# A change to a kernel

A Trainium2 kernel in Tile for eight cores. Each change is traced through the code before it is run; then its result is given, and at the end why.

## The inputs

From the reference program:

~~~python
kernel_name = 'mk_adj_resnorm_d2_adj_512_871908'
def setup_float32(seed: int = 0):
    np.random.seed(seed)
    _w = jnp.asarray
    def _rec_inputs():
        import jax
        import jax.numpy as jnp
        _gk = jax.random.key(0)
        x = -0.001547 + 1.001 * jax.random.normal(jax.random.fold_in(_gk, 1), (128, 128, 512), jnp.float32)
        _a = jax.random.bernoulli(jax.random.fold_in(_gk, 2), 0.0625, (128, 128))
        _a = jnp.logical_or(_a, jnp.swapaxes(_a, -1, -2))
        _a = jnp.logical_or(_a, jnp.eye(128, dtype=bool))
        _af = _a.astype(jnp.float32)
        _af = _af * jax.random.uniform(jax.random.fold_in(_gk, 3), (128, 128), jnp.float32, 0.05, 0.237401)
        adj = _af
        return x, adj
    x, adj = _rec_inputs()
    def _L0_gnn_setup():
        import jax, jax.numpy as jnp
        import numpy as np
        key = jax.random.key(0)
        k1, k2, k3, k4 = jax.random.split(key, 4)
        B, D, N = (4, 128, 512)
        scale = 1.0 / np.sqrt(2 * D)
        x = jax.random.normal(k1, (B, D, N), dtype=jnp.float32)
        W1 = jax.random.normal(k2, (D, D), dtype=jnp.float32) * scale
        W2 = jax.random.normal(k3, (D, D), dtype=jnp.float32) * scale
        b = jax.random.normal(k4, (D,), dtype=jnp.float32) * scale
        return {'x': x, 'W1': W1, 'W2': W2, 'b': b}
    _L0_gnn_all = _L0_gnn_setup()
    _L0_gnn_in = {k: v for k, v in _L0_gnn_all.items() if k in ('b', )}
    del _L0_gnn_all
    def _L1_gnn_setup():
        import jax, jax.numpy as jnp
        import numpy as np
        B, N, D, H = (16, 1025, 512, 8)
        LN_EPS = 1e-05
        def _make_mask(key, n):
            n_proto = n - 1
            adj = jax.random.bernoulli(key, 0.03, (n_proto, n_proto)).astype(jnp.float32)
            adj = jnp.clip(adj + adj.T + jnp.eye(n_proto, dtype=jnp.float32), 0.0, 1.0)
            mask = jnp.zeros((n, n), dtype=jnp.float32)
            mask = mask.at[0, :].set(1.0).at[:, 0].set(1.0)
            mask = mask.at[1:, 1:].set(adj)
            return mask
        key = jax.random.key(0)
        ks = jax.random.split(key, 7)
        s = 1.0 / np.sqrt(D)
        return {'x': jax.random.normal(ks[0], (B, N, D), dtype=jnp.float32), 'w_qkv': jax.random.uniform(ks[1], (D, 3 * D), dtype=jnp.float32, minval=-s, maxval=s), 'w_proj': jax.random.uniform(ks[2], (D, D), dtype=jnp.float32, minval=-s, maxval=s), 'b_proj': jnp.zeros((D,), dtype=jnp.float32), 'ln_gamma': jnp.ones((D,), dtype=jnp.float32), 'ln_beta': jnp.zeros((D,), dtype=jnp.float32), 'attn_mask': _make_mask(ks[3], N)}
    _L1_gnn_all = _L1_gnn_setup()
    _L1_gnn_in = {k: v for k, v in _L1_gnn_all.items() if k in ('w_qkv', 'w_proj', 'b_proj', 'ln_gamma', 'ln_beta', )}
    del _L1_gnn_all
    return {
        "x": x,
        "adj": adj,
        "L0_gnn_b": _L0_gnn_in["b"],
        "L1_gnn_w_qkv": _L1_gnn_in["w_qkv"],
        "L1_gnn_w_proj": _L1_gnn_in["w_proj"],
        "L1_gnn_b_proj": _L1_gnn_in["b_proj"],
        "L1_gnn_ln_gamma": _L1_gnn_in["ln_gamma"],
        "L1_gnn_ln_beta": _L1_gnn_in["ln_beta"],
    }
def setup_inputs():
    return {k: jnp.asarray(v).astype(jnp.bfloat16) for k, v in setup_float32(0).items()}
~~~

## The kernel

This version passes the check below.

~~~python
from concourse import bass, mybir
from concourse.libnrt import PhysicalAddress, get_dma_mask_from_physical, logical_to_physical_core_id
BF = mybir.dt.bfloat16
F32 = mybir.dt.float32
ALU = mybir.AluOpType
ACTF = mybir.ActivationFunctionType
AX = mybir.AxisListType
PSUM = mybir.dt.float32
N_ARMS = 128
NB = 16
EPS = 1e-5
CHUNKS = [4, 4, 4, 2, 1, 1]
def input_shard_spec():
    return {"x": (("core_a", "core_b", "hbm"), None, None)}
def route(arm, frm, to):
    base = arm.logical - arm.logical % 8
    node = arm.pa.node_id % 2
    s = logical_to_physical_core_id(base + frm, node)
    t = logical_to_physical_core_id(base + to, node)
    return PhysicalAddress.from_phys(t), get_dma_mask_from_physical(s, t)
def kernel(tc, ins, outs):
    from contextlib import ExitStack
    nc = tc.nc
    out = outs[0]
    ET = mybir.EngineType
    x = ins["x"]
    with ExitStack() as es:
        cpool = es.enter_context(tc.sbuf_pool(name="const", bufs=1))
        rpool = es.enter_context(tc.sbuf_pool(name="recv", bufs=1))
        sb = es.enter_context(tc.sbuf_pool(name="sb", bufs=2))
        sm = es.enter_context(tc.sbuf_pool(name="sm", bufs=4))
        pmm = es.enter_context(tc.psum_pool(name="pmm", bufs=4))
        patt = es.enter_context(tc.psum_pool(name="patt", bufs=2))
        dpool = es.enter_context(tc.tile_pool(name="dram", bufs=1, space=bass.MemoryType.DRAM))
        recv = [
            (dpool.tile([7, 128, n, 512], BF, name=f"recv{c}") if c < 2
             else rpool.tile([128, 7, n, 512], BF, name=f"recv{c}"))
            for c, n in enumerate(CHUNKS)
        ]
        def slot(c, q):
            return recv[c][q] if c < 2 else recv[c][:, q]
        outt = [rpool.tile([128, n, 512], BF, name=f"outt{c}") for c, n in enumerate(CHUNKS)]
        cc = es.enter_context(
            tc.collective(replica_groups=[list(range(8))], shared_outs=[t[:] for t in recv], sems=len(CHUNKS))
        )
        adj = cpool.tile([128, 128], BF, name="adj")
        nc.sync.dma_start(out=adj[:], in_=ins["adj"][:, :])
        xg = []
        for g in range(4):
            t = cpool.tile([128, 4, 512], BF, name=f"x{g}")
            xg.append(t)
        for b in range(4):
            nc.sync.dma_start(out=xg[0][:, b], in_=x[b])
        wqkv = [cpool.tile([128, 1536], BF, name=f"wqkv{k}") for k in range(4)]
        wpr = cpool.tile([128, 4, 512], BF, name="wpr")
        for k in range(4):
            nc.scalar.dma_start(out=wqkv[k][:], in_=ins["L1_gnn_w_qkv"][128 * k:128 * (k + 1), :])
        bvec = cpool.tile([128, 1], BF, name="bvec")
        nc.gpsimd.dma_start(out=bvec[:], in_=ins["L0_gnn_b"].rearrange("(p o) -> p o", o=1))
        for g in range(1, 4):
            nc.sync.dma_start(out=xg[g][:], in_=x[4 * g:4 * g + 4].rearrange("b p f -> p b f"))
        nc.sync.dma_start(out=wpr[:], in_=ins["L1_gnn_w_proj"].rearrange("(k p) n -> p k n", p=128))
        rows = cpool.tile([128, 3, 512], BF, name="rows")
        for i, nm in enumerate(["L1_gnn_b_proj", "L1_gnn_ln_gamma", "L1_gnn_ln_beta"]):
            nc.sync.dma_start(out=rows[:, i], in_=ins[nm].rearrange("(o n) -> o n", o=1).to_broadcast([128, 512]))
        gam, bet = rows[:, 1], rows[:, 2]
        ident = cpool.tile([128, 128], BF, name="ident")
        nc.gpsimd.memset(ident[:], 1.0)
        nc.gpsimd.affine_select(
            out=ident[:], in_=ident[:], compare_op=ALU.is_equal, fill=0.0, base=0,
            pattern=[[-1, 128]], channel_multiplier=1)
        mhalf = cpool.tile([128, 4], F32, name="mhalf")
        nc.gpsimd.memset(mhalf[:], -0.5)
        adjT_ps = pmm.tile([128, 128], BF, name="mm")
        nc.tensor.transpose(adjT_ps[:], adj[:], ident[:])
        adjT = cpool.tile([128, 128], BF, name="adjT")
        nc.vector.tensor_copy(adjT[:], adjT_ps[:])
        negm = cpool.tile([128, 128], BF, name="negm")
        nc.vector.tensor_scalar(negm[:], adj[:], 0.0, -1e30, op0=ALU.is_equal, op1=ALU.mult)
        bigT = cpool.tile([128, 128], BF, name="bigT")
        nc.vector.tensor_scalar(bigT[:], adjT[:], 0.0, 3e38, op0=ALU.not_equal, op1=ALU.mult)
        sel = cpool.tile([128, 4, 128], BF, name="sel")
        seld = cpool.tile([128, 64], BF, name="seld")
        nc.vector.tensor_tensor(seld[:], ident[:, 0:64], ident[:, 64:128], op=ALU.add)
        nc.vector.tensor_copy(sel[:], seld[:, 0:4].unsqueeze(2).to_broadcast([128, 4, 128]))
        NV = 6
        vaug = [cpool.tile([128, 8, 65], BF, name=f"vaug{i}") for i in range(NV)]
        nmx = [cpool.tile([128, 2, 64], BF, name=f"nmx{i}") for i in range(2)]
        for t in vaug:
            nc.gpsimd.memset(t[:, :, 64:65], 1.0)
        for t in nmx:
            nc.gpsimd.memset(t[:], 0.0)
        bcen = cpool.tile([128, 512], BF, name="bcen")
        wpc = cpool.tile([128, 4, 512], BF, name="wpc")
        def proj_weights():
            ws = cpool.tile([128, 5], F32, name="ws")
            nc.vector.tensor_reduce(ws[:, 0:4], wpr[:], axis=AX.X, op=ALU.add)
            nc.vector.tensor_reduce(ws[:, 4:5], rows[:, 0], axis=AX.X, op=ALU.add)
            wm = cpool.tile([128, 5], F32, name="wm")
            nc.vector.tensor_scalar(wm[:], ws[:], -1.0 / 512, None, op0=ALU.mult)
            for k in range(4):
                nc.vector.tensor_scalar(wpc[:, k], wpr[:, k], wm[:, k:k + 1], None, op0=ALU.add)
            nc.vector.tensor_scalar(bcen[:], rows[:, 0], wm[:, 4:5], None, op0=ALU.add)
        tl0 = cpool.tile([128, NB], F32, name="tl0")
        mv = cpool.tile([128, NB, 2], F32, name="mv")
        r1 = cpool.tile([128, NB], F32, name="r1")
        nb1 = cpool.tile([128, NB], F32, name="nb1")
        x1 = [cpool.tile([128, 4, 512], BF, name=f"x1_{g}") for g in range(4)]
        def l0(b):
            a = pmm.tile([128, 512], F32, name="mm")
            nc.tensor.matmul(a[:], lhsT=adjT[:], rhs=xg[b // 4][:, b % 4], start=True, stop=True)
            nc.vector.tensor_reduce(tl0[:, b:b + 1], a[:], axis=AX.X, op=ALU.max)
            st = sm.tile([128, 6], F32, name="st")
            nc.vector.bn_stats(st[:], xg[b // 4][:, b % 4])
            nc.vector.bn_aggr(mv[:, b], st[:])
        def ln1(b0, n):
            s = slice(b0, b0 + n)
            e = nc.vector
            t = sm.tile([128, 4], F32, name="t")
            e.tensor_scalar(t[:, :n], tl0[:, s], bvec[:], 0.0, op0=ALU.add, op1=ALU.max)
            my = sm.tile([128, 4], F32, name="my")
            e.tensor_tensor(my[:, :n], mv[:, s, 0], t[:, :n], op=ALU.add)
            ve = sm.tile([128, 4], F32, name="ve")
            nc.gpsimd.tensor_scalar(ve[:, :n], mv[:, s, 1], EPS, None, op0=ALU.add)
            nc.gpsimd.tensor_tensor(r1[:, s], ve[:, :n], mhalf[:, :n], op=ALU.pow)
            dm = sm.tile([128, 4], F32, name="dm")
            e.tensor_tensor(dm[:, :n], t[:, :n], my[:, :n], op=ALU.subtract)
            e.tensor_tensor(nb1[:, s], dm[:, :n], r1[:, s], op=ALU.mult)
        x1T = {}
        def norm1(b, eng):
            if eng == "act":
                nc.scalar.activation(x1[b // 4][:, b % 4], xg[b // 4][:, b % 4], ACTF.Identity,
                                     bias=nb1[:, b:b + 1], scale=r1[:, b:b + 1])
            else:
                e = nc.vector if eng == "dve" else nc.gpsimd
                e.tensor_scalar(x1[b // 4][:, b % 4], xg[b // 4][:, b % 4], r1[:, b:b + 1], nb1[:, b:b + 1],
                                op0=ALU.mult, op1=ALU.add)
        def xpose(b):
            g = b // 4
            if b % 4 == 0:
                x1T[g] = sb.tile([128, 4, 512], BF, name="x1T")
            p = pmm.tile([128, 4, 128], BF, name="mm")
            for k in range(4):
                nc.tensor.transpose(p[:, k], x1[g][:, b % 4, 128 * k:128 * k + 128], ident[:])
            nc.scalar.copy(x1T[g][:, :, 128 * (b % 4):128 * (b % 4) + 128], p[:])
        qT, kT = {}, {}
        def qk(g, ot):
            if ot == 0:
                qT[g] = sb.tile([128, 4, 512], BF, name="qT")
                kT[g] = sb.tile([128, 4, 512], BF, name="kT")
            p = pmm.tile([128, 512], F32, name="mm")
            j = ot // 2
            col = (0 if ot % 2 == 0 else 512) + 128 * j
            for k in range(4):
                nc.tensor.matmul(p[:], lhsT=wqkv[k][:, col:col + 128], rhs=x1T[g][:, k], start=(k == 0), stop=(k == 3))
            if ot % 2 == 0:
                nc.scalar.activation(qT[g][:, j], p[:], ACTF.Copy, scale=0.125)
            else:
                nc.scalar.copy(kT[g][:, j], p[:])
        def vmm(b):
            g, i = b // 4, b % 4
            p = pmm.tile([128, 8, 64], F32, name="mm")
            for k in range(4):
                nc.tensor.matmul(p[:], lhsT=x1T[g][:, k, 128 * i:128 * i + 128], rhs=wqkv[k][:, 1024:1536],
                                 start=(k == 0), stop=(k == 3))
            nc.scalar.copy(vaug[b % NV][:, :, 0:64], p[:])
        nmT, PT, osb = {}, {}, {}
        def scores(b):
            g, i = b // 4, b % 4
            tok = slice(128 * i, 128 * i + 128)
            s = patt.tile([128, 2, 4, 128], F32, name="att")
            for e in range(2):
                nc.tensor.matmul(s[:, e], lhsT=ident[:], rhs=negm[:].unsqueeze(1).to_broadcast([128, 4, 128]),
                                 start=True, stop=False)
            for j in range(4):
                for e in range(2):
                    r = slice(64 * e, 64 * e + 64)
                    nc.tensor.matmul(s[:, e, j], lhsT=qT[g][r, j, tok], rhs=kT[g][r, j, tok], start=False, stop=(j == 3))
            m = nmx[b % 2]
            nc.vector.tensor_reduce(m[:, :, 0:4], s[:], axis=AX.X, op=ALU.max, negate=True)
            p = pmm.tile([128, 128], BF, name="mm")
            nc.tensor.transpose(p[:], m[:].rearrange("p a b -> p (a b)"), ident[:])
            nmT[b] = sm.tile([128, 128], BF, name="nmT")
            nc.vector.tensor_copy(nmT[b][:], p[:])
        def scoresT(b):
            g, i = b // 4, b % 4
            tok = slice(128 * i, 128 * i + 128)
            s = patt.tile([128, 2, 4, 128], F32, name="att")
            for j in range(4):
                for e in range(2):
                    r = slice(64 * e, 64 * e + 64)
                    nc.tensor.matmul(s[:, e, j], lhsT=kT[g][r, j, tok], rhs=qT[g][r, j, tok], start=True, stop=False)
                    nc.tensor.matmul(s[:, e, j], lhsT=sel[r, j], rhs=nmT[b][r, :], start=False, stop=True)
            pe = sb.tile([128, 8, 128], BF, name="pe")
            nc.scalar.activation(pe[:], s[:].rearrange("p a j n -> p (a j) n"), ACTF.Exp)
            PT[b] = sb.tile([128, 8, 128], BF, name="PT")
            nc.vector.tensor_tensor(PT[b][:], pe[:], bigT[:].unsqueeze(1).to_broadcast([128, 8, 128]), op=ALU.min)
        def av(b):
            o = patt.tile([128, 2, 512], F32, name="att")
            ov = o[:, :, 0:260].rearrange("p a (j d) -> p a j d", d=65)
            for j in range(4):
                for e in range(2):
                    nc.tensor.matmul(ov[:, e, j], lhsT=PT[b][:, 4 * e + j], rhs=vaug[b % NV][:, 2 * j + e],
                                     start=True, stop=True)
            rc = sm.tile([128, 2, 4], F32, name="rc")
            nc.vector.reciprocal(rc[:], ov[:, :, :, 64])
            osb[b] = sb.tile([128, 4, 2, 64], BF, name="osb")
            nc.vector.tensor_tensor(osb[b][:].rearrange("p j a d -> p a j d"), ov[:, :, :, 0:64],
                                    rc[:].unsqueeze(3).to_broadcast([128, 2, 4, 64]), op=ALU.mult)
        oT, oc = {}, {}
        def otr(b):
            p = pmm.tile([128, 4, 128], BF, name="mm")
            for k in range(4):
                nc.tensor.transpose(p[:, k], osb[b][:, k].rearrange("p a d -> p (a d)"), ident[:])
            oT[b] = sb.tile([128, 4, 128], BF, name="oT")
            nc.scalar.copy(oT[b][:], p[:])
        def proj(b):
            p = pmm.tile([128, 512], F32, name="mm")
            for k in range(4):
                nc.tensor.matmul(p[:], lhsT=oT[b][:, k], rhs=wpc[:, k], start=(k == 0), stop=(k == 3))
            oc[b] = sb.tile([128, 512], BF, name="oc")
            nc.vector.tensor_tensor(oc[b][:], p[:], bcen[:], op=ALU.add)
        def fin(b):
            junk = sb.tile([128, 512], BF, name="junk")
            ss = sm.tile([128, 1], F32, name="ss")
            nc.scalar.activation(junk[:], oc[b][:], ACTF.Square, accum_out=ss[:])
            v2 = sm.tile([128, 1], F32, name="v2")
            nc.gpsimd.tensor_scalar(v2[:], ss[:], 1.0 / 512, EPS, op0=ALU.mult, op1=ALU.add)
            r2 = sm.tile([128, 1], F32, name="r2")
            nc.gpsimd.tensor_tensor(r2[:], v2[:], mhalf[:, 0:1], op=ALU.pow)
            u = sb.tile([128, 512], BF, name="u")
            nc.gpsimd.tensor_tensor(u[:], x1[b // 4][:, b % 4], bet, op=ALU.add)
            w = sb.tile([128, 512], BF, name="w")
            nc.vector.tensor_scalar(w[:], gam, r2[:], 1.0, op0=ALU.mult, op1=ALU.add)
            pr = sb.tile([128, 512], BF, name="pr")
            nc.vector.tensor_tensor(pr[:], oc[b][:], w[:], op=ALU.mult)
            z = sb.tile([128, 512], BF, name="z")
            nc.vector.tensor_tensor(z[:], pr[:], u[:], op=ALU.add)
            st = sm.tile([128, 6], F32, name="st2")
            nc.vector.bn_stats(st[:], z[:])
            mz = sm.tile([128, 2], F32, name="mz")
            nc.vector.bn_aggr(mz[:], st[:])
            vz = sm.tile([128, 1], F32, name="vz")
            nc.gpsimd.tensor_scalar(vz[:], mz[:, 1:2], EPS, None, op0=ALU.add)
            rz = sm.tile([128, 1], F32, name="rz")
            nc.gpsimd.tensor_tensor(rz[:], vz[:], mhalf[:, 0:1], op=ALU.pow)
            c, i = where[b]
            nc.gpsimd.tensor_scalar(outt[c][:, i], z[:], mz[:, 0:1], rz[:], op0=ALU.subtract, op1=ALU.mult)
            if i == CHUNKS[c] - 1:
                send(c, b - i)
        where = {}
        for c, n in enumerate(CHUNKS):
            for i in range(n):
                where[len(where)] = (c, i)
        def send(c, b0):
            n = CHUNKS[c]
            s = cc.sems[c]
            for arm in tc.SwitchCoreId(engines=[ET.Pool, ET.SP], n=N_ARMS):
                r = arm.logical % 8
                if r == 0:
                    tot = sum(bin(route(arm, q, 0)[1]).count("1") for q in range(1, 8))
                    if c == 0:
                        cc.wait_entry_barrier(synchronizes=[t[:] for t in recv])
                    nc.sync.dma_start(out=out[b0:b0 + n].rearrange("b p f -> p b f"), in_=outt[c][:])
                    cc.wait_inc(s, tot, acquire=[recv[c][:]])
                    for q in range(1, 8):
                        nc.sync.dma_start(
                            out=out[16 * q + b0:16 * q + b0 + n].rearrange("b p f -> p b f"), in_=slot(c, q - 1))
                else:
                    t, m = route(arm, r, 0)
                    cc.remote_dma(slot(c, r - 1), outt[c][:], remote_sem=s, pid=t.pnc, routing_id=t.rid,
                                  dma_engine_mask=m)
        for b in range(4):
            l0(b)
        ln1(0, 4)
        for b in range(4):
            norm1(b, ["dve", "act", "pool", "dve"][b])
            xpose(b)
        proj_weights()
        for ot in range(8):
            qk(0, ot)
            if ot < 4:
                l0(4 + ot)
        ln1(4, 4)
        for b in range(4, 8):
            norm1(b, "pool")
            xpose(b)
        for b in range(8, 16):
            l0(b)
        ln1(8, 4)
        ln1(12, 4)
        for i in range(-1, NB + 1):
            n = i + 1
            g1 = n // 4 + 1
            if n < NB:
                scores(n)
                if g1 < 4:
                    qk(g1, 2 * (n % 4))
            if 0 <= i < NB:
                otr(i)
            if n < NB:
                vmm(n)
                scoresT(n)
                if n + 8 < NB:
                    norm1(n + 8, "pool")
            if 0 <= i < NB:
                proj(i)
            if n < NB:
                if g1 < 4:
                    qk(g1, 2 * (n % 4) + 1)
                if n + 8 < NB:
                    xpose(n + 8)
                av(n)
            if 0 <= i < NB:
                fin(i)
~~~

## The check

Each version is built for the chip and then run in the instruction-level simulator with its race detector on. The run must end, and the outputs must be finite and agree with the reference within bounds. A version can fail by a data race, a semaphore race, a deadlock, NaN or inf, wrong values, a read of memory that it has not written, or a refusal by the build. The simulator fills memory that was never written with NaN and refuses most reads of bytes that still belong to an earlier tile. Tile gives a tile its slot at its first write; tiles of one tag take their slots in the order in which the code first writes them, while other ready work may be reordered; a deadlock over slots is found when the kernel is built.

## Change 1, to the kernel above

~~~diff
--- before.py
+++ after.py
@@ -51,12 +51,12 @@
             xg.append(t)
         for b in range(4):
             nc.sync.dma_start(out=xg[0][:, b], in_=x[b])
+        bvec = cpool.tile([128, 1], BF, name="bvec")
+        nc.sync.dma_start(out=bvec[:], in_=ins["L0_gnn_b"].rearrange("(p o) -> p o", o=1))
         wqkv = [cpool.tile([128, 1536], BF, name=f"wqkv{k}") for k in range(4)]
         wpr = cpool.tile([128, 4, 512], BF, name="wpr")
         for k in range(4):
-            nc.scalar.dma_start(out=wqkv[k][:], in_=ins["L1_gnn_w_qkv"][128 * k:128 * (k + 1), :])
-        bvec = cpool.tile([128, 1], BF, name="bvec")
-        nc.gpsimd.dma_start(out=bvec[:], in_=ins["L0_gnn_b"].rearrange("(p o) -> p o", o=1))
+            nc.sync.dma_start(out=wqkv[k][:], in_=ins["L1_gnn_w_qkv"][128 * k:128 * (k + 1), :])
         for g in range(1, 4):
             nc.sync.dma_start(out=xg[g][:], in_=x[4 * g:4 * g + 4].rearrange("b p f -> p b f"))
         nc.sync.dma_start(out=wpr[:], in_=ins["L1_gnn_w_proj"].rearrange("(k p) n -> p k n", p=128))
@@ -138,7 +138,7 @@
         def xpose(b):
             g = b // 4
             if b % 4 == 0:
-                x1T[g] = sb.tile([128, 4, 512], BF, name="x1T")
+                x1T[g] = sb.tile([128, 4, 512], BF, name="x1T", bufs=3)
             p = pmm.tile([128, 4, 128], BF, name="mm")
             for k in range(4):
                 nc.tensor.transpose(p[:, k], x1[g][:, b % 4, 128 * k:128 * k + 128], ident[:])
@@ -165,23 +165,26 @@
                                  start=(k == 0), stop=(k == 3))
             nc.scalar.copy(vaug[b % NV][:, :, 0:64], p[:])
         nmT, PT, osb = {}, {}, {}
+        S = {}
+        def smask(b):
+            S[b] = patt.tile([128, 2, 4, 128], F32, name="att")
+            for e in range(2):
+                nc.tensor.matmul(S[b][:, e], lhsT=ident[:], rhs=negm[:].unsqueeze(1).to_broadcast([128, 4, 128]),
+                                 start=True, stop=False)
         def scores(b):
             g, i = b // 4, b % 4
             tok = slice(128 * i, 128 * i + 128)
-            s = patt.tile([128, 2, 4, 128], F32, name="att")
-            for e in range(2):
-                nc.tensor.matmul(s[:, e], lhsT=ident[:], rhs=negm[:].unsqueeze(1).to_broadcast([128, 4, 128]),
-                                 start=True, stop=False)
+            s = S[b]
             for j in range(4):
                 for e in range(2):
                     r = slice(64 * e, 64 * e + 64)
                     nc.tensor.matmul(s[:, e, j], lhsT=qT[g][r, j, tok], rhs=kT[g][r, j, tok], start=False, stop=(j == 3))
-            m = nmx[b % 2]
-            nc.vector.tensor_reduce(m[:, :, 0:4], s[:], axis=AX.X, op=ALU.max, negate=True)
+            nc.vector.tensor_reduce(nmx[b % 2][:, :, 0:4], s[:], axis=AX.X, op=ALU.max, negate=True)
+        def nmtr(b):
             p = pmm.tile([128, 128], BF, name="mm")
-            nc.tensor.transpose(p[:], m[:].rearrange("p a b -> p (a b)"), ident[:])
+            nc.tensor.transpose(p[:], nmx[b % 2][:].rearrange("p a b -> p (a b)"), ident[:])
             nmT[b] = sm.tile([128, 128], BF, name="nmT")
-            nc.vector.tensor_copy(nmT[b][:], p[:])
+            nc.scalar.copy(nmT[b][:], p[:])
         def scoresT(b):
             g, i = b // 4, b % 4
             tok = slice(128 * i, 128 * i + 128)
@@ -231,7 +234,7 @@
             u = sb.tile([128, 512], BF, name="u")
             nc.gpsimd.tensor_tensor(u[:], x1[b // 4][:, b % 4], bet, op=ALU.add)
             w = sb.tile([128, 512], BF, name="w")
-            nc.vector.tensor_scalar(w[:], gam, r2[:], 1.0, op0=ALU.mult, op1=ALU.add)
+            nc.gpsimd.tensor_scalar(w[:], gam, r2[:], 1.0, op0=ALU.mult, op1=ALU.add)
             pr = sb.tile([128, 512], BF, name="pr")
             nc.vector.tensor_tensor(pr[:], oc[b][:], w[:], op=ALU.mult)
             z = sb.tile([128, 512], BF, name="z")
@@ -245,7 +248,9 @@
             rz = sm.tile([128, 1], F32, name="rz")
             nc.gpsimd.tensor_tensor(rz[:], vz[:], mhalf[:, 0:1], op=ALU.pow)
             c, i = where[b]
-            nc.gpsimd.tensor_scalar(outt[c][:, i], z[:], mz[:, 0:1], rz[:], op0=ALU.subtract, op1=ALU.mult)
+            nz = sm.tile([128, 1], F32, name="nz")
+            nc.vector.tensor_scalar(nz[:], mz[:, 0:1], rz[:], -1.0, op0=ALU.mult, op1=ALU.mult)
+            nc.scalar.activation(outt[c][:, i], z[:], ACTF.Identity, bias=nz[:], scale=rz[:])
             if i == CHUNKS[c] - 1:
                 send(c, b - i)
         where = {}
@@ -270,46 +275,59 @@
                     t, m = route(arm, r, 0)
                     cc.remote_dma(slot(c, r - 1), outt[c][:], remote_sem=s, pid=t.pnc, routing_id=t.rid,
                                   dma_engine_mask=m)
-        for b in range(4):
-            l0(b)
-        ln1(0, 4)
-        for b in range(4):
-            norm1(b, ["dve", "act", "pool", "dve"][b])
-            xpose(b)
-        proj_weights()
-        for ot in range(8):
-            qk(0, ot)
-            if ot < 4:
-                l0(4 + ot)
-        ln1(4, 4)
-        for b in range(4, 8):
-            norm1(b, "pool")
-            xpose(b)
-        for b in range(8, 16):
-            l0(b)
-        ln1(8, 4)
-        ln1(12, 4)
-        for i in range(-1, NB + 1):
-            n = i + 1
-            g1 = n // 4 + 1
-            if n < NB:
-                scores(n)
+        with tc.manual_schedule(engines={ET.PE}):
+            for b in range(4):
+                l0(b)
+                ln1(b, 1)
+                norm1(b, ["dve", "act"][b % 2])
+            for b in range(4):
+                xpose(b)
+            proj_weights()
+            for ot in range(8):
+                qk(0, ot)
+                if ot < 4:
+                    l0(4 + ot)
+            ln1(4, 4)
+            vmm(0)
+            smask(0)
+            scores(0)
+            for b in range(4, 8):
+                norm1(b, "pool")
+            for b in range(8, 16):
+                l0(b)
+            nmtr(0)
+            for b in range(4, 8):
+                xpose(b)
+            ln1(8, 4)
+            ln1(12, 4)
+            qk(1, 0)
+            qk(1, 1)
+            norm1(8, "pool")
+            xpose(8)
+            for n in range(0, NB + 1):
+                g1, t = (n + 1) // 4 + 1, 2 * ((n + 1) % 4)
+                if n + 1 < NB:
+                    smask(n + 1)
+                if n < NB:
+                    scoresT(n)
+                if n + 1 < NB:
+                    scores(n + 1)
                 if g1 < 4:
-                    qk(g1, 2 * (n % 4))
-            if 0 <= i < NB:
-                otr(i)
-            if n < NB:
-                vmm(n)
-                scoresT(n)
-                if n + 8 < NB:
-                    norm1(n + 8, "pool")
-            if 0 <= i < NB:
-                proj(i)
-            if n < NB:
+                    qk(g1, t)
+                if n >= 1:
+                    otr(n - 1)
+                if n + 1 < NB:
+                    vmm(n + 1)
+                    nmtr(n + 1)
+                if n >= 1:
+                    proj(n - 1)
+                if n + 9 < NB:
+                    norm1(n + 9, "pool")
+                if n < NB:
+                    av(n)
                 if g1 < 4:
-                    qk(g1, 2 * (n % 4) + 1)
-                if n + 8 < NB:
-                    xpose(n + 8)
-                av(n)
-            if 0 <= i < NB:
-                fin(i)
+                    qk(g1, t + 1)
+                if n + 9 < NB:
+                    xpose(n + 9)
+                if n >= 1:
+                    fin(n - 1)
~~~

### Trace

1. The hunks in order.
 - Loads: `bvec` moves from the Pool queue to SP, and the four `wqkv[k]` loads from ACT to SP.
 - `x1T` takes `bufs=3`.
 - `scores` is split: `smask(b)` writes the mask into `S[b]` (tag "att"), `scores(b)` accumulates and reduces into `nmx[b % 2]`, and `nmtr(b)` transposes into `nmT[b]`, now copied by ACT.
 - `w` moves from DVE to Pool.
 - The last step of `fin` becomes `nz` on DVE (new tag in `sm`) and an ACT `Identity` into `outt[c][:, i]`.
 - The driver is rewritten under `tc.manual_schedule(engines={ET.PE})`, which touches every "mm" and "att" tile and the tags x1T, qT, kT, nmT, PT, osb, oT, oc.

2. Loads. Does any reader come before its loader in the code? `bvec` is first read in `ln1(0, 1)`, and `wqkv` in `qk(0, 0)`; both follow the loads. Shapes are unchanged, and no cast or accumulate is asked of the hardware path. Tile makes the waits for each reader. Closed.

3. Space. `x1T` grows by 4 KiB per partition. Constants come to about 66 KiB: x 16, x1 16, wqkv 12, vaug 6, wpr 4, wpc 4, rows 3, the rest small. The SBUF `recv` tiles are 28+14+7+7 = 56 KiB and `outt` is 16. `sb` is x1T 12, qT 8, kT 8, pe 4, PT 4, and nine small tags of 2 KiB or less, about 54 in all. `sm` is a few KiB. The total is near 195 of about 208 KiB. PSUM is unchanged: four "mm" banks plus two "att" tiles of 2 banks each, 8 banks. It fits.

4. Mask and accumulation. `smask(n+1)` now runs before `scoresT(n)`, and `scores(n+1)` after it. Could `scoresT(n)`, with its `start=True`, clear the bits set by the mask? The Trainium skill's page on PSUM says a first matmul clears bits over the bank it writes. `S[n+1]` is live until its reduce, so `scoresT(n)` lies in the other slot's two banks. "mm" tiles lie in other banks again. The mask sets the bits on all 512 columns of each bank, and the `start=False` matmuls add. Row half `e` always goes with bank `e`, so the two row tiles never share a bank. Values hold.

5. "att" slots, two of them. First writes run S0, S1, sT0, av0, S2, sT1, av1, S3 and so on. At n=0, S1 takes the second slot. sT0 needs S0 released; its reader is the reduce of `scores(0)`, whose matmuls were issued before the loop. av0 comes after `scores(1)` on PE, so both S1 (through its reduce) and sT0 (through Exp) can be released. At n=1, S2 takes what remains free after av0. sT1 then needs av0 released, by `reciprocal` and the multiply into `osb[0]`, which wait on no later PE work. `osb` has two slots, and `osb[0]` and `osb[1]` are the first two. At n=7, sT7 needs av6 free, and `osb[6]` needs `osb[4]`, read by `otr(4)` at n=5. At n=15 there is no new S; sT15 and av15 follow S15 and av14. No cycle.

6. Is `nmT[n]` ready in PE order for `scoresT(n)`? `nmtr(0)` precedes the loop, and `nmtr(n+1)` in trip n follows `scores(n+1)` and precedes `scoresT(n+1)` in trip n+1. `nmx[b % 2]` is rewritten by `scores(n+2)` in trip n+1, after `nmtr(n)` was issued; Tile tracks that read against the write. Columns 4 to 63 still hold the memset zeros, so nothing unwritten is transposed.

7. "mm" slots. Every "mm" tile is first written by PE in code order, and its readers on DVE or ACT follow at once. `xpose(0)` needs `x1[0]`, from `norm1(0)`, whose `ln1(0, 1)` reads only `l0(0)`. In `proj`, `oc` has two slots: `oc[n-1]` needs `oc[n-3]`, read in `fin(n-3)` two trips earlier. `fin` waits on no later PE instruction. `oT` and `PT` go the same way: `otr(n-1)` needs `proj(n-3)`, and `PT[n]` needs `av(n-2)`. No cycle.

8. `x1T`, three slots. `x1T[2]` is first written by `xpose(8)` before the loop, while `vmm(1..3)` still need `x1T[0]`; with two slots PE order would block here, with three it does not. `x1T[3]` comes at n=3 through `xpose(12)`; the last reader of `x1T[0]` is `vmm(3)` at n=2. Closed by `bufs=3`.

9. `qT`/`kT`, two slots. `qk(1, 0..1)` precede the loop; n=0 gives 2 and 3, n=1 gives 4 and 5, n=2 gives 6 and 7. `scores(4)` at n=3 finds all eight. At n=3 `qk(2, 0)` takes the slot of `qT[0]`, whose last readers, `scoresT(3)`, stand earlier in the same trip. It reads `x1T[2]`, complete with `xpose(11)` at n=2. At n=7 `qk(3, 0)` follows `scoresT(7)`, and `xpose(15)` was at n=6. At n=11 `g1` is 4, so it ends.

10. Coverage. `l0`: 0–3, 4–7, 8–15. `ln1`: four of width 1, then 4, 8, 12. `norm1` and `xpose`: 0–3, 4–7, 8, then 9–15 at n=0..6. `vmm`: 0, then 1–15. `otr`, `proj` and `fin` reach 15 at n=16. `ln1(b, 1)` uses `t[:, :1]` and `mhalf[:, :1]`, and writes the column that `norm1(b)` reads. Is `vaug` overwritten early? `vmm(n+1)` takes the buffer of `av(n-5)`, long issued.

11. `fin`. `nz = mz * rz * -1`, and ACT computes `rz*z + nz = (z - mean)*rz`, the earlier formula. Both pointers are [128,1] F32 in SBUF, as in `norm1`'s ACT form. `w` on Pool reads SBUF only, with a pointer `r2` and an immediate, as Pool's `norm1` does. `nmT` copied by ACT reads PSUM and writes SBUF, which is allowed.

12. `send`. `outt[c]` is now written by ACT, no longer by Pool. Does the send wait? `outt[c][:]` is an operand of both `nc.sync.dma_start` and `cc.remote_dma`, so the dependency covers all written blocks of the chunk. Semaphores, masks and `wait_inc` totals are untouched. How the core switch combines with a hand-ordered PE is not in the printed lines; it names only Pool and SP, and nothing on PE reads what it produces.

13. Forecast. No fault was found. The riskiest change is fixed PE order against the two "att" slots with `smask(n+1)` ahead of `scoresT(n)`; it closes because `av(n-1)` and `scores(n)` were issued a trip earlier and their readers need nothing later on PE. The version should pass. The remaining doubt is a slot cycle in the builder's own handling of the switch.

Verdict before the run: it passes the check (chance of passing: 84 in 100).

### Result

The version passed the check.

## Why change 1 passed

A near version read memory that it had not written, or went out of bounds:

~~~text
concourse.bass_interp.WorkerFailure: Worker process crashed during simulation: 1 (exit code 1), 2 (exit code 1), 3 (exit code 1), 4 (exit code 1), 5 (exit code 1), 6 (exit code 1), 7 (exit code 1), 8 (exit code 1)
Worker 1 raised RuntimeError: Attempt to read data for sbuf tensor qT_542 (id: 106) accessed memory that's uninitialized
(The other workers' errors are in this exception's `raised`, and on stderr.)
~~~

From that version to this one:

~~~diff
--- before.py
+++ after.py
@@ -139,5 +139,5 @@
             g = b // 4
             if b % 4 == 0:
-                x1T[g] = sb.tile([128, 4, 512], BF, name="x1T")
+                x1T[g] = sb.tile([128, 4, 512], BF, name="x1T", bufs=3)
             p = pmm.tile([128, 4, 128], BF, name="mm")
             for k in range(4):
@@ -301,6 +301,10 @@
             ln1(8, 4)
             ln1(12, 4)
+            qk(1, 0)
+            qk(1, 1)
+            norm1(8, "pool")
+            xpose(8)
             for n in range(0, NB + 1):
-                g1 = n // 4 + 1
+                g1, t = (n + 1) // 4 + 1, 2 * ((n + 1) % 4)
                 if n + 1 < NB:
                     smask(n + 1)
@@ -309,6 +313,6 @@
                 if n + 1 < NB:
                     scores(n + 1)
-                if n < NB and g1 < 4:
-                    qk(g1, 2 * (n % 4))
+                if g1 < 4:
+                    qk(g1, t)
                 if n >= 1:
                     otr(n - 1)
@@ -318,12 +322,12 @@
                 if n >= 1:
                     proj(n - 1)
+                if n + 9 < NB:
+                    norm1(n + 9, "pool")
                 if n < NB:
-                    if n + 8 < NB:
-                        norm1(n + 8, "pool")
                     av(n)
-                    if g1 < 4:
-                        qk(g1, 2 * (n % 4) + 1)
-                    if n + 8 < NB:
-                        xpose(n + 8)
+                if g1 < 4:
+                    qk(g1, t + 1)
+                if n + 9 < NB:
+                    xpose(n + 9)
                 if n >= 1:
                     fin(n - 1)
~~~

The easiest place to break is the order between the PE's `scores(n + 1)` and the `qk` calls that fill the tiles it reads. `scores(4)` runs at n=3 and reads `qT[1]` and `kT[1]` at all four `j`. PE order is fixed by `tc.manual_schedule(engines={ET.PE})`, and a read traced before its write gets no dependency on that write.

The near version used `g1 = n // 4 + 1` with `qk(g1, 2 * (n % 4))`, called after `scores(n + 1)`. Its calls `qk(1, 6)` and `qk(1, 7)`, which write `j = 3`, came at n=3, behind `scores(4)`. The message, an uninitialized read of `qT_542`, fits that; the tile instance is likely `qT[1]`, since the message does not give the group.

This version issues `qk(1, 0)` and `qk(1, 1)` before the loop and sets `t = 2 * ((n + 1) % 4)`, so 6 and 7 come at n=2. Groups 2 and 3 finish at n=6 and n=10, before `scores(8)` at n=7 and `scores(12)` at n=11.

The shift makes `qk(2, 0)` run at n=3, so all of `x1T[2]` must be filled by then. `xpose(8)` before the loop and `xpose(n + 9)` put `xpose(11)` at n=2. For `qk(3, 0)` at n=7, `xpose(15)` is at n=6. The rule, that the simulator refuses unwritten reads, comes from the stated check and the message.

On a chip. No chip run of this version is shown, and a pass in the simulator leaves that open.

The trace in hindsight. The forecast was right. Step 9 decided it: it traces `qk` 2 to 7 over n=0..2 and "`scores(4)` at n=3 finds all eight", exactly what the near version lacked.

Step 3, "nine small tags": there are eight (osb, oT, oc, junk, u, w, pr, z), so `sb` is 52 KiB, not 54; it still fits.

Step 8, "with two slots PE order would block here": `x1T` is written by `nc.scalar.copy` on ACT, not PE. The near version, with two slots, placed `xpose(8)` before `vmm(2)` and `vmm(3)` and still built. Two slots with the new order: not run.

Step 11, "a pointer `r2` and an immediate, as Pool's `norm1` does": that form takes two pointers.

The pass settles step 12's doubt about the core switch under fixed PE order, in the simulator.

To carry over. When a hand-ordered engine's consumer is moved one trip earlier, recount the trip in which each producer call writes the last block of the tile, and then the producers of that producer's own inputs.
